# A change to a kernel

A Trainium2 kernel in raw Bass. Each change is traced through the code before it is run; then its result is given, and at the end why.

## The inputs

From the reference program:

~~~python
kernel_name = 'mk_decoder_postln_d1_seqx_r8_d3d1ed'
~~~

The reference program's inputs, by name, type and shape:

~~~text
x: float32 [64, 64, 256]
ctx_2048: float32 [64, 64, 256]
L0_attn_qkv_w: float32 [768, 256]
L0_attn_qkv_b: float32 [768]
L0_attn_out_w: float32 [256, 256]
L0_attn_out_b: float32 [256]
L0_attn_alibi_slopes: float32 [16]
L0_xattn_Wh: float32 [2, 128, 128]
L0_xattn_wg_w: float32 [256, 256]
L0_xattn_wo_w: float32 [256, 256]
L0_xattn_gn_gamma: float32 [256]
L0_xattn_gn_beta: float32 [256]
L0_ffn_gate_w: float32 [64, 256]
L0_ffn_experts_w1: float32 [64, 176, 256]
L0_ffn_experts_w2: float32 [64, 256, 176]
L0_ffn_shared_gate_up: float32 [704, 256]
L0_ffn_shared_down: float32 [256, 352]
~~~

## The kernel

This version passes the check below. Parts that the changes do not touch are left out, as marked.

~~~python
from contextlib import ExitStack
import math
import numpy as np
import concourse.bass as bass
from concourse import mybir
F32 = mybir.dt.float32
BF16 = mybir.dt.bfloat16
I32 = mybir.dt.int32
U32 = mybir.dt.uint32
ACT = mybir.ActivationFunctionType
ALU = mybir.AluOpType
AX = mybir.AxisListType.X
P = 128
B, S, D = 64, 64, 256
T = B * S
NT = T // P
# ... lines 17 to 19 left out
E, I, K = 64, 176, 6
# ... lines 21 to 33 left out
ORD = NT + 1
# ... lines 35 to 44 left out
def decoder_layer(nc, a, out):
    listd = nc.dram_tensor("expert_rows", ((BLOCKS + 1) * P, ROW), F32, kind="Internal").ap()
    yd = nc.dram_tensor("expert_results", (T * K, D), F32, kind="Internal").ap()
    with ExitStack() as ctx:
# ... lines 49 to 55 left out
        def ev(name, t):
            n = PER_TILE.get(name, 1)
            return sem(name), (t + 1 + CREDIT) * n
        def paged(step, t):
            return sem("page_steps"), (t + CREDIT) * len(PAGE) + PAGE.index(step) + 1
        def clipped(name, t):
            return ev(name, min(t, NT - 1) if isinstance(t, int) else t)
# ... lines 63 to 67 left out
        def tiles(eng, lags, ways=2):
            deep = -(-max(l for l, _ in lags) // ways) * ways
            for s in range(deep):
                for l, f in lags:
                    if s - l >= 0:
                        f((s - l) // ways, (s - l) % ways)
            with eng.Fori(0, (NT - deep) // ways) as i:
                for r in range(ways):
                    for l, f in lags:
                        f(i + (deep + r - l) // ways, (r - l) % ways)
            for s in range(NT, NT + deep):
                for l, f in lags:
                    if 0 <= s - l < NT:
                        f((s - l) // ways, (s - l) % ways)
# ... lines 82 to 154 left out
        places = const("places", a["places"], [P, NT, K])
# ... lines 156 to 166 left out
        xall = sb("xall", [P, NT, D])
        arena = sb("arena", [P, NT * 2 * P + 10816])
# ... lines 169 to 175 left out
        xtall = part([NT, 2, P])
# ... lines 177 to 190 left out
        for name in ("ln1", "gn", "ln2", "ln3"):
# ... lines 192 to 194 left out
        shift = {(name, u): (sb(f"{name}_nm{u}", [P, 1]), sb(f"{name}_sh{u}", [P, 1]))
                 for name in ("ln1", "gn", "ln2", "ln3") for u in range(2)}
        for u in range(2):
            ln["ln3", 2 + u] = ln["gn", u]
            shift["ln3", 2 + u] = shift["gn", u]
# ... lines 200 to 219 left out
        wsum, winv = (sb(n, [P, NT]) for n in ("wsum", "winv"))
        weights = sb("weights", [P, NT, K])
        pair_ve, pair_nm, pair_rs, pair_sh = ([sb(f"pair_{n}{u}", [P, 2]) for u in range(2)] for n in ("ve", "nm", "rs", "sh"))
        fill, after, offset, need, jump, base, place, current = (
            sb(n, [P, E]) for n in ("fill", "after", "offset", "need", "jump", "base", "place", "current"))
        pages = [sb(f"pages{u}", [P, E]) for u in range(2)]
        taken_pages = part([NT, E])
# ... lines 227 to 232 left out
        taken_of, is_taken, count_of, nth = (spare[1][0:E, i * NT:(i + 1) * NT] for i in range(4))
        page_list, starts = (spare[1][0:E, 4 * NT + i * ORD:4 * NT + (i + 1) * ORD] for i in range(2))
        pages_of = spare[1][0:E, 4 * NT + 2 * ORD:4 * NT + 2 * ORD + E]
        cum_t = spare[1][0:E, 4 * NT + 2 * ORD + E:4 * NT + 2 * ORD + E + 1]
        hits, hit_pages = (prob[u][0:E].rearrange("p h n -> p (h n)").rearrange("p (o t) -> p o t", o=NT) for u in range(2))
# ... lines 238 to 261 left out
        x_used[0] = NT * 2 * P
# ... lines 263 to 287 left out
        ps_taken = psum[0:E, 4, 0:2 * NT].rearrange("p (t c) -> p t c", c=2)
# ... lines 289 to 311 left out
        def two(stage):
            return lambda k, u: stage(2 * k + u // 2, u % 2)
# ... lines 314 to 325 left out
        def _(sp):
# ... lines 327 to 346 left out
            tiles(sp, [(0, load_a), (0, fill), (6, load_b)])
# ... lines 348 to 351 left out
            tiles(sp, [(0, load_c)], ways=4)
            prime(sp, "out_st0", "out_st1", "out_st2", "out_st3")
            sp.wait_ge(*ev("zw_ready", NT - 1))
# ... lines 355 to 380 left out
            tiles(sp, [(0, load_e)], ways=4)
        @block.tensor
        def _(pe):
# ... lines 384 to 485 left out
                q.then_inc(sem("mxt_ready"), 1)
            def b_scores(k, u):
                t = 2 * k + u
                pe.wait_ge(*ev("mxt_evac", t))
                pe.wait_ge(*ld("cbt_ld", k, u))
                pe.wait_ge(*clipped("s_read", t + 6))
                pe.wait_ge(*ev("a_kept", t - 1))
                for h in range(RH):
                    for b in range(2):
                        own = slice(b * S, (b + 1) * S)
                        q = pe.matmul(ps_a[own, h, :], cbt[u][:, h, own], mxt[u][:, h, own], start=True, stop=True)
                q.then_inc(sem("a_added"), 1)
            tiles(pe, [(0, project_v), (0, project_qk), (7, b_scores), (5, b_transpose), (1, prob_transpose(0)), (6, b_mix),
                       (3, out_project), (0, scores), (1, prob_transpose(1)), (2, out_transpose), (1, attend)])
            pe.wait_ge(*ev("ln1_sum", NT - 1))
            pe.wait_ge(sem("late_consts"), n_late)
            pe.wait_ge(*ev("a_kept", NT - 1))
            for h in range(RH):
                q = pe.matmul(ps_ad[:, h, :], pair[:], adiag[:, h, :], start=True, stop=True)
            q.then_inc(sem("ad_ready"), 1)
            pe.wait_ge(sem("abd_done"), 2)
            def c_z_gate(k, u):
                t = 4 * k + u
                pe.wait_ge(*ld("cn_ld", k, u))
                pe.wait_ge(*ev("w_evac", t - 1))
                for h in range(RH):
                    q = pe.matmul(ps_z[:, h, :], cn[u][:, h * P:(h + 1) * P], abd[:, h, :], start=True, stop=True)
                for m in range(2):
                    for c in range(2):
                        q = pe.matmul(ps_w[:, m, :], wg[:, c, m * P:(m + 1) * P], slot(xtall, t)[:, c, :],
                                      start=c == 0, stop=c == 1)
                q.then_inc(sem("zw_ready"), 1)
            def c_out(k, u):
                t = 2 * k + u
                pe.wait_ge(*ev("z_evac", t))
                pe.wait_ge(*ev("gn_done", t - 1))
                for h in range(RH):
                    q = pe.matmul(ps_co[:, h * P:(h + 1) * P], zt[u][:, h, :], wh[:, h, :], start=True, stop=True)
                q.then_inc(sem("co_ready"), 1)
            def c_transpose(k, u):
                t = 2 * k + u
                pe.wait_ge(*ev("gn_done", t))
                pe.wait_ge(*ev("yt_done", t - 1))
                for c in range(2):
                    q = pe.transpose(ps_ct[:, c, :], ln["gn", u][5][:, c * P:(c + 1) * P], ident[:])
                q.then_inc(sem("ct_ready"), 1)
            def c_project(k, u):
                t = 2 * k + u
                pe.wait_ge(*ev("gt_done", t))
                pe.wait_ge(*ev("xsh_done", t - 4))
                for c in range(2):
                    q = pe.matmul(ps_cr, gt[u][:, c, :], wo[:, c, :], start=c == 0, stop=c == 1)
                q.then_inc(sem("cr_ready"), 1)
            def x2_transpose(k, u):
                t = 4 * k + u
                pe.wait_ge(*ev("ln2_done", t))
                pe.wait_ge(*ev("x2t_evac", t - 1))
                for c in range(2):
                    q = pe.transpose(ps_x2t[:, c, :], row[u][:, c * P:(c + 1) * P], ident[:])
                q.then_inc(sem("x2t_ready"), 1)
            def router(k, u):
                t = 2 * k + u
                pe.wait_ge(*ev("x2t_evac", t))
                pe.wait_ge(*ev("rank_read", t - 1))
                for c in range(2):
                    q = pe.matmul(ps_lg, x2t[u][:, c, :], wgate[:, c, :], start=c == 0, stop=c == 1)
                q.then_inc(sem("lg_ready"), 1)
            def ranks(k, u):
                t = 2 * k + u
                pe.wait_ge(*ev("mask_done", t))
                for ps, w in ((ps_before, tri), (ps_total, ones)):
                    q = pe.matmul(ps, w[:], chosen[u][:], start=True, stop=True)
                q.then_inc(sem("rank_ready"), 1)
            def shared_up(g):
                ps = (ps_g, ps_u)[g]
                def stage(k, u):
# ... lines 562 to 567 stand in the diff
                            col = g * SH + SE[m]
                            q = pe.matmul(ps[:, m, :], sgu[:, c, col:col + P], x2t[u][:, c, :],
                                          start=c == 0, stop=c == 1)
                    q.then_inc(sem("gu_ready"), 1)
                return stage
            def shared_down(k, u):
                t = 2 * k + u
                pe.wait_ge(*ev("sh_done", t))
                pe.wait_ge(*ev("xsh_done", t - 1))
                pe.wait_ge(*clipped("ln2_sum", t + 3))
# ... lines 578 to 586 stand in the diff
            q.then_inc(sem("taken_ready"), 1)
            pe.wait_ge(sem("pages_done"), 1)
            pe.matmul(ps_start, tri_f[0:E, 0:E], pages_of, start=True, stop=True)
            pe.matmul(ps_cum, pages_of, tri_f[0:E, 0:E + 1], start=True, stop=True).then_inc(sem("cum_ready"), 1)
            pe.wait_ge(sem("own_b_done"), 1)
            pe.matmul(ps_exp, ones_f[0:E, :], before_b, start=True, stop=True)
            pe.matmul(ps_first, starts, own_b, start=True, stop=True).then_inc(sem("first_ready"), 1)
            pe.wait_ge(sem("page_list_done"), 2)
            pe.matmul(ps_page, page_list, own_b, start=True, stop=True).then_inc(sem("page_ready"), 1)
            pe.wait_ge(sem("found_done"), 1)
            pe.matmul(ps_order, ones_f[0:ORD, :], found, start=True, stop=True).then_inc(sem("order_ready"), 1)
            pe.wait_ge(sem("tables"), 1)
            def b_down(k, u):
                q = 2 * k + u
                pe.wait_ge(*quad("silu_done", q))
                pe.wait_ge(*quad("y_evac", q - 1))
                for v in range(4):
                    pe.matmul(ps_uy[:, v, :], uhm[:, 4 * u + v, :], uw[:, 4 * u + v, 2 * (IM + IQ) + D:UW],
                              start=True, stop=False)
                for v in range(4):
                    own = slice(v % 2 * IQ, v % 2 * IQ + IR)
                    m = pe.matmul(ps_uy[:, v, :], uhr[own, 2 * u + v // 2, :], uw[own, 4 * u + v, 2 * (IM + IQ):2 * (IM + IQ) + D],
                                  start=False, stop=True)
                m.then_inc(sem("y_ready"), 1)
            def b_up(k, u):
                q = 2 * k + u
                pe.wait_ge(*quad("ux_evac", q))
                pe.wait_ge(*quad("silu_done", q - 1))
                pe.wait_ge(*ev("w_copied", q))
                for j in range(2):
                    for c in range(2):
                        for h in range(2):
                            v = 2 * j + h
                            m = pe.matmul(ps_hr[h * IQ:(h + 1) * IQ, j * P:(j + 1) * P],
                                          uw[:, 4 * u + v, c * (IM + IQ) + IM:(c + 1) * (IM + IQ)],
                                          uxt[:, 8 * u + 2 * v + c, :], start=c == 0, stop=c == 1)
                m.then_inc(sem("h_ready"), 1)
                for v in range(4):
                    for c in range(2):
                        m = pe.matmul(ps_hm[:, v * P:(v + 1) * P], uw[:, 4 * u + v, c * (IM + IQ):c * (IM + IQ) + IM],
                                      uxt[:, 8 * u + 2 * v + c, :], start=c == 0, stop=c == 1)
                m.then_inc(sem("h_ready"), 1)
            def b_x_t(k, u):
                q = 2 * k + u
                pe.wait_ge(sem(f"ur_ld{u}"), 64 * (k + 1))
                pe.wait_ge(*quad("ux_evac", q - 1))
                for v in range(4):
                    for c in range(2):
                        m = pe.transpose(ps_ux[:, v // 2, (2 * (v % 2) + c) * P:(2 * (v % 2) + c + 1) * P],
                                         ur[:, 4 * u + v, c * P:(c + 1) * P], ident[:])
                m.then_inc(sem("ux_ready"), 1)
            quads(pe, [(3, b_down), (2, b_up), (1, b_x_t)])
        @block.scalar
        def _(act):
            load_consts(act, "qkv_consts", qkv_consts[1:])
            load_consts(act, "bias_consts", bias_consts)
            act.preload_act_table(ACT.Exp)
            credit(act, "v_evac", "ln1_done", "gn_done", "ln2_done", "ln3_done", "q_evac", "exp_done", "pt_evac", "ot_evac", "xbt_evac", "z_evac", "w_evac", "yt_done",
                   "x2t_evac", "lg_evac", "ntop_done", "wexp_done", "tope_done", "th_done",
                   "silu_done", "y_evac")
            act.wait_ge(sem("qkv_consts"), n_qkv)
            act.activation(bqs[:], bqk[:, 0:2], ACT.Copy, scale=float(HD) ** -0.5).then_inc(sem("bqs_done"), 1)
            act.wait_ge(sem("bqs_done"), 1)
            act.wait_ge(sem("vbd_zeroed"), 6)
            def load_xt(k, u):
                t = 2 * k + u
                if not isinstance(t, int) or t >= 2:
                    act.wait_ge(*ev("qk_ready", t - 2))
                    load(act, xt[u][:], a["x_t"][:, bass.ds(t * P, P)].rearrange("(c p) n -> p c n", p=P), f"xt_ld{u}")
            def norm_apply(name, t, u, src, dst=None):
                act.wait_ge(*ev(name + "_rstd", t))
                _, _, _, _, rs, y = ln[name, u]
                act.activation(y[:] if dst is None else dst, src, ACT.Identity, bias=shift[name, u][1][:],
                               scale=rs[:]).then_inc(sem(name + "_done"), 1)
            def apply1(k, u):
                act.wait_ge(*ev("xb_kept", 2 * k + u - 2))
# ... lines 663 to 693 left out
                    q = act.activation(vbd[u][own].rearrange("p b (g a d) -> p b g a d", a=2, d=VD)[:, :, :, par, 0:HD],
                                       ps_v[own].rearrange("p b (g d) -> p b g d", d=HD), ACT.Copy)
                q.then_inc(sem("v_evac"), 1)
            def ot_evac(k, u):
                t = 2 * k + u
                act.wait_ge(*ev("ot_ready", t))
                act.wait_ge(*ev("r_ready", t - 2))
                for c in range(2):
                    q = act.activation(ot[u][:, c, :], ps_ot[:, c, :], ACT.Identity, bias=bv[:, c:c + 1])
                q.then_inc(sem("ot_evac"), 1)
            def xbt_evac(k, u):
                t = 2 * k + u
                act.wait_ge(*ev("xbt_ready", t))
                act.activation(slot(xtall, t), ps_bt, ACT.Copy).then_inc(sem("xbt_evac"), 1)
            tiles(act, [(2, v_evac), (3, exps), (2, q_evac), (7, xbt_evac), (3, pt_evac(0)), (0, load_xt), (6, apply1),
                        (3, pt_evac(1)), (4, ot_evac)])
            act.wait_ge(sem("late_consts"), n_late)
            def z_evac(k, u):
                t = 2 * k + u
                act.wait_ge(*ev("zw_ready", t))
                act.wait_ge(*ev("co_ready", t - 2))
                act.activation(zt[u][:], ps_z, ACT.Copy).then_inc(sem("z_evac"), 1)
            def w_evac(k, u):
                t = 2 * k + u
                act.wait_ge(*ev("zw_ready", t))
                act.wait_ge(*ev("gt_done", t - 2))
                act.activation(wt[u][:], ps_w, ACT.Relu).then_inc(sem("w_evac"), 1)
            def group_apply(k, u):
                t = 2 * k + u
                act.wait_ge(*ev("ct_ready", t - 2))
                act.wait_ge(*ev("pair_done", t))
                act.activation(ln["gn", u][5][:], ps_co, ACT.Identity, bias=pair_sh[u][:, 0:1],
                               scale=pair_rs[u][:, 0:1]).then_inc(sem("gn_done"), 1)
            def apply2(k, u):
                t = 4 * k + u
                act.wait_ge(*ev("scattered", t - 4))
                act.wait_ge(*ev("xsh_done", t - 4))
                act.activation(row[u][:, D + K:ROW], slot(places, t), ACT.Copy)
                act.wait_ge(*ev("pair_done", t + 2))
                own = u % 2
                act.activation(row[u][:, 0:D], ln["ln2", u % 2][0][:], ACT.Identity, bias=pair_sh[own][:, 1:2],
                               scale=pair_rs[own][:, 1:2]).then_inc(sem("ln2_done"), 1)
            def scale_shift(k, u):
                t = 2 * k + u
                act.wait_ge(*ev("ct_ready", t))
                act.wait_ge(*ev("gt_done", t - 2))
                for c in range(2):
                    q = act.activation(yt[u][:, c, :], ps_ct[:, c, :], ACT.Identity, bias=beta[:, c:c + 1],
                                       scale=gamma[:, c:c + 1])
                q.then_inc(sem("yt_done"), 1)
            def x2t_evac(k, u):
                t = 2 * k + u
                act.wait_ge(*ev("x2t_ready", t))
                act.wait_ge(*ev("gu_ready", t - 2))
                act.activation(x2t[u][:], ps_x2t, ACT.Copy).then_inc(sem("x2t_evac"), 1)
            def lg_evac(k, u):
                t = 2 * k + u
                act.wait_ge(*ev("lg_ready", t))
                act.wait_ge(*ev("rest_done", t - 2))
                act.activation(lg[u][:, 0:E], ps_lg, ACT.Copy).then_inc(sem("lg_evac"), 1)
            def top6_negative(k, u):
                t = 2 * k + u
                act.wait_ge(*ev("top_done", t))
                act.wait_ge(*ev("wexp_done", t - 2))
                act.activation(ntop[u][:], top[u][:, 0:1], ACT.Copy, scale=-1.0).then_inc(sem("ntop_done"), 1)
            def w_exp(k, u):
                t = 2 * k + u
                act.wait_ge(*ev("ntop_done", t))
                act.activation(slot(weights, t), top[u][:, 0:K], ACT.Exp, bias=ntop[u][:],
                               accum_out=wsum[:, bass.ds(t, 1)]).then_inc(sem("wexp_done"), 1)
            def top6_float(k, u):
                t = 4 * k + u
                act.wait_ge(*ev("topi_done", t))
                act.activation(row[u][:, D:D + K], topi[u % 2][:, 0:K], ACT.Copy).then_inc(sem("tope_done"), 1)
            def th_g(k, u):
                t = 2 * k + u
# ... lines 770 to 778 stand in the diff
            def load_rows(k, u, *pages_of_two):
                q = 2 * k + u
                act.wait_ge(*ev("ux_ready", q - 2))
                act.wait_ge(*ev("uplace_done", q - 2))
                settle(act)
                for v in range(4):
                    word = pages_of_two[v // 2]
                    page = word >> 8 if v % 2 else word & 255
                    act.dma_start(ur[:, 4 * u + v, :], listd[bass.ds(page * P, P), :]).then_inc(sem(f"ur_ld{u}"), 16)
            def y_evac(k, u):
                act.wait_ge(*ev("y_ready", 2 * k + u))
                act.wait_ge(sem(f"y_out{u}"), 64 * k + 16)
                act.activation(uy[:, 4 * u:4 * u + 2, :], ps_uy[:, 0:2, :], ACT.Copy)
                act.activation(uy[:, 4 * u + 2:4 * u + 4, :], ps_uy[:, 2:4, :], ACT.Copy).then_inc(sem("y_evac"), 1)
            def silu(k, u):
                q = 2 * k + u
                act.wait_ge(*ev("y_ready", q - 2))
                act.wait_ge(*half("h_ready", q, 0))
                act.activation(uhr[:, 2 * u:2 * u + 2, :], ps_hr.rearrange("p (b n) -> p b n", b=2), ACT.Silu)
                act.wait_ge(*half("h_ready", q, 1))
                act.activation(uhm[:, 4 * u:4 * u + 4, :], ps_hm.rearrange("p (b n) -> p b n", b=4), ACT.Silu)\
                   .then_inc(sem("silu_done"), 1)
            quads(act, [(0, load_rows), (3, y_evac), (2, silu)], (load_rows,), order, 2, 1 << 16)
            def apply3(k, u):
                act.wait_ge(*stored("out_st", k, u))
                norm_apply("ln3", 4 * k + u, u, ln["ln3", u][0][:])
            def store_e(k, u):
                t = 4 * k + u
                act.wait_ge(*ev("ln3_done", t))
                act.dma_start(out[rows(t), :], ln["ln3", u][5][:]).then_inc(sem(f"out_st{u}"), 16)
            tiles(act, [(0, apply3), (0, store_e)], ways=4)
            for u in range(4):
                act.wait_ge(sem(f"out_st{u}"), 16 * (NT // 4 + 1))
        @block.gpsimd
        def _(pool):
            pool.memset(eps[:, 0:1], LN_EPS).then_inc(sem("pool_const"), 1)
            pool.memset(eps[:, 1:2], GN_EPS).then_inc(sem("pool_const"), 1)
            pool.memset(mhalf[:], -0.5).then_inc(sem("pool_const"), 1)
            pool.memset(minus[:], -1.0).then_inc(sem("pool_const"), 1)
            for h in range(2):
                pool.dma_start(junk[0:1, 12 + h:13 + h], a["ident"][0:1, h:h + 1]).then_inc(sem(f"y_out{h}"), 16)
            pool.wait_ge(sem("pool_const"), 4)
            credit(pool, "xnb_done", "ln1_rstd", "ln3_rstd", "scattered", "ln1_var", "ln3_var", "ln1_pow", "ln3_pow",
                   "pair_pow")
            pool.wait_ge(sem("first_consts"), n_first)
            def rstd(name, col, ways=2):
                def stage(k, u):
                    t = ways * k + u
                    _, _, mv, ve, rs, _ = ln[name, u]
                    pool.wait_ge(*ev(name + "_mv", t))
                    pool.tensor_tensor(ve[:], mv[:, 1:2], eps[:, col:col + 1], ALU.add).then_inc(sem(name + "_var"), 1)
                    pool.wait_ge(*ev(name + "_var", t))
                    pool.wait_ge(*ev(name + "_done", t - ways))
                    pool.tensor_tensor(rs[:], ve[:], mhalf[:], ALU.pow)
                    nm, sh_ = shift[name, u]
                    pool.tensor_tensor(nm[:], mv[:, 0:1], minus[:], ALU.mult).then_inc(sem(name + "_pow"), 1)
                    pool.wait_ge(*ev(name + "_pow", t))
                    pool.tensor_tensor(sh_[:], nm[:], rs[:], ALU.mult).then_inc(sem(name + "_rstd"), 1)
                return stage
            def add_bias(k, u):
                t = 2 * k + u
                pool.wait_ge(*ld("xn_ld", k, u))
                pool.wait_ge(*ev("ln1_sum", t - 2))
                pool.tensor_tensor(xnb[u][:], xn[u][:], bout[:], ALU.add).then_inc(sem("xnb_done"), 1)
            tiles(pool, [(0, add_bias), (2, rstd("ln1", 0))])
            pool.wait_ge(sem("filled"), 16 * 2 * NT)
            def pair_rstd(t, u):
                pool.wait_ge(*clipped("gn_ve", t))
                pool.wait_ge(*ev("ln2_ve", t - 2))
                pool.wait_ge(*ev("gn_done", t - 2))
                pool.wait_ge(*ev("ln2_done", t - 4))
                pool.tensor_tensor(pair_rs[u][:], pair_ve[u][:], mhalf[:].to_broadcast([P, 2]), ALU.pow)\
                    .then_inc(sem("pair_pow"), 1)
            def pair(k, u):
                pair_rstd(4 * k + u, u % 2)
            def scatter(k, u):
                t = 4 * k + u
                if isinstance(t, int) and NT - 4 <= t <= NT - 3:
# ... lines 857 to 867 left out
            tiles(pool, [(1, pair), (5, scatter), (6, scatter_end)], ways=4)
# ... lines 869 to 878 left out
            tiles(pool, [(0, rstd("ln3", 0, 4))], ways=4)
        @block.vector
        def _(dve):
# ... lines 882 to 892 left out
            credit(dve, "k_evac", "s_read", "max_done", "centred", "rinv_done", "o_norm", "ln1_sum",
# ... lines 894 to 896 left out
                   "rank_read", "dest_done", "sg_done", "sh_done", "xsh_done", "xb_kept", "a_kept", "ux_evac", "w_copied",
# ... lines 898 to 905 left out
            def norm_stats(name, t, u, src, ways=2):
                norm_sums(name, t, u, src)
                norm_mean(name, t, u, ways)
            def norm_sums(name, t, u, src):
                dve.bn_stats(ln[name, u][1][:], src).then_inc(sem(name + "_stat"), 1)
            def norm_mean(name, t, u, ways=2):
                _, st, mv, _, _, _ = ln[name, u]
                dve.wait_ge(*ev(name + "_stat", t))
                dve.wait_ge(*ev(name + "_done", t - ways))
# ... lines 915 to 979 left out
            tiles(dve, [(0, k_evac), (7, keep_a), (6, mxt_evac), (0, softmax), (3, residual1), (1, o_inverse), (3, sums1), (1, o_norm),
# ... lines 981 to 1005 left out
            def pair_in(name, col, ahead):
                def stage(k, u):
                    t = 4 * k + u
                    own = (u + ahead) % 2
                    mv = ln[name, u % 2][2]
                    dve.wait_ge(*ev(name + "_mv", t))
                    dve.wait_ge(*ev("pair_pow", t + ahead - 2))
                    dve.tensor_scalar(pair_ve[own][:, col:col + 1], mv[:, 1:2], (GN_EPS, LN_EPS)[col], None, ALU.add)\
                       .then_inc(sem(name + "_ve"), 1)
                    dve.wait_ge(*ev("pair_done", t + ahead - 2))
                    dve.tensor_scalar(pair_nm[own][:, col:col + 1], mv[:, 0:1], -1.0, None, ALU.mult)\
                       .then_inc(sem(name + "_nm"), 1)
                return stage
# ... lines 1019 to 1023 left out
            def pair_shift(k, u):
                pair_product(4 * k + u, u % 2)
            def group_sums(k, u):
                t = 2 * k + u
                dve.wait_ge(*ev("co_ready", t))
                norm_sums("gn", t, u, ps_co)
            def group_mean(k, u):
                norm_mean("gn", 2 * k + u, u)
            def gated(k, u):
                t = 2 * k + u
                dve.wait_ge(*ev("yt_done", t))
                dve.wait_ge(*ev("w_evac", t))
                dve.wait_ge(*ev("cr_ready", t - 2))
                dve.tensor_tensor(gt[u][:], yt[u][:], wt[u][:], ALU.mult).then_inc(sem("gt_done"), 1)
            def residual2(k, u):
                t = 2 * k + u
                r = ln["ln2", u][0]
# ... lines 1041 to 1043 left out
            def sums2(k, u):
                t = 2 * k + u
                dve.wait_ge(*ev("ln2_sum", t))
                norm_sums("ln2", t, u, ln["ln2", u][0][:])
            def mean2(k, u):
                norm_mean("ln2", 2 * k + u, u)
            def top6(k, u):
                t = 2 * k + u
                dve.wait_ge(*ev("lg_evac", t))
                dve.wait_ge(*ev("wexp_done", t - 2))
                settle(dve)
                dve.max(top[u][:], lg[u][:, 0:E]).then_inc(sem("top_done"), 1)
            def top6_only(k, u):
                t = 2 * k + u
                dve.wait_ge(*ev("top_done", t))
                dve.tensor_copy(topm[u][:, 0:K], top[u][:, 0:K]).then_inc(sem("topm_done"), 1)
            def top6_index(k, u):
                t = 2 * k + u
                dve.wait_ge(*ev("top_done", t))
                settle(dve)
                dve.max_index(topi[u][:], top[u][:], lg[u][:, 0:E]).then_inc(sem("topi_done"), 1)
            def top6_out(k, u):
                t = 2 * k + u
                dve.wait_ge(*ev("topm_done", t))
                settle(dve)
                dve.match_replace(rest[u][:], topm[u][:], lg[u][:], -HUGE).then_inc(sem("rest_done"), 1)
            def top6_mask(k, u):
                t = 2 * k + u
                dve.wait_ge(*ev("rest_done", t))
                dve.wait_ge(*ev("rank_ready", t - 2))
                dve.tensor_scalar(chosen[u][:], rest[u][:, 0:E], -HUGE / 2, None, ALU.is_le).then_inc(sem("mask_done"), 1)
            def page_offsets(k, u):
                t = 2 * k + u
                dve.wait_ge(*ev("rank_ready", t))
                dve.wait_ge(*paged("filled", t - 1))
                dve.tensor_tensor(offset[:], ps_before, fill[:], ALU.add)
                dve.tensor_tensor(after[:], ps_total, fill[:], ALU.add).then_inc(sem("rank_read"), 1)
            def page_need(k, u):
                dve.wait_ge(*ev("rank_read", 2 * k + u))
                dve.tensor_scalar(need[:], after[:], float(P), float(P), ALU.is_gt, ALU.mult).then_inc(sem("page_steps"), 1)
            def page_start(k, u):
                t = 2 * k + u
                dve.wait_ge(*paged("need", t))
                dve.tensor_tensor_scan(pages[u][:], ones_f[:], need[:], pages[1 - u][:, E - 1:E], ALU.mult, ALU.add)                   .then_inc(sem("page_steps"), 1)
            def page_filled(k, u):
                dve.tensor_tensor(fill[:], after[:], need[:], ALU.subtract).then_inc(sem("page_steps"), 1)
            def page_beyond(k, u):
                if isinstance(k, int) and NT - 3 <= 2 * k + u <= NT - 2:
                    pair_product(2 * k + u + 3, (u + 1) % 2)
                dve.wait_ge(*paged("start", 2 * k + u))
                dve.scalar_tensor_tensor(jump[:], offset[:], float(CHOSEN + P), pages[u][:], ALU.is_ge, ALU.mult)                   .then_inc(sem("page_steps"), 1)
            def page_taken(k, u):
                t = 2 * k + u
                dve.scalar_tensor_tensor(slot(taken_pages, t), after[:], float(P), pages[u][:], ALU.is_gt, ALU.mult)                   .then_inc(sem("page_steps"), 1)
            def page_base(k, u):
                t = 2 * k + u
                dve.wait_ge(*paged("beyond", t))
                dve.scalar_tensor_tensor(base[:], current[:], float(P), jump[:], ALU.add, ALU.max).then_inc(sem("page_steps"), 1)
            def page_place(k, u):
                dve.wait_ge(*paged("base", 2 * k + u))
                dve.tensor_tensor(place[:], offset[:], base[:], ALU.add).then_inc(sem("page_steps"), 1)
            def page_moved(k, u):
                t = 2 * k + u
                dve.wait_ge(*paged("taken", t))
                dve.tensor_tensor(current[:], current[:], slot(taken_pages, t), ALU.max).then_inc(sem("page_steps"), 1)
            def page_top(k, u):
                dve.wait_ge(*paged("place", 2 * k + u))
                settle(dve)
                dve.max(top_place[:], place[:]).then_inc(sem("page_steps"), 1)
            def destinations(k, u):
                t = 4 * k + u
                dve.wait_ge(*paged("top", t))
                dve.wait_ge(*ev("scattered", t - 4))
                dve.tensor_scalar(dest[u][:], top_place[:, 0:K], float(-CHOSEN - P), None, ALU.add).then_inc(sem("dest_done"), 1)
            def shared_gate(k, u):
                t = 2 * k + u
                dve.wait_ge(*ev("th_done", t))
                dve.wait_ge(*ev("sh_done", t - 2))
                dve.scalar_tensor_tensor(sg[u], th[u], 1.0, ps_g, ALU.add, ALU.mult).then_inc(sem("sg_done"), 1)
            def shared_mul(k, u):
                t = 2 * k + u
                dve.wait_ge(*ev("sg_done", t))
                dve.wait_ge(*ev("gu_ready", t))
                dve.wait_ge(*ev("sd_ready", t - 2))
                dve.scalar_tensor_tensor(sh[u], sg[u], 0.5, ps_u, ALU.mult, ALU.mult).then_inc(sem("sh_done"), 1)
            def add_shared(k, u):
                t = 4 * k + u
# ... lines 1131 to 1143 stand in the diff
                steps[0] += 1
                q.then_inc(sem("tab"), 1)
                dve.wait_ge(sem("tab"), steps[0])
            dve.wait_ge(sem("taken_ready"), 1)
            done(dve.tensor_copy(taken_of, ps_taken[:, :, 0]))
            done(dve.tensor_scalar(is_taken, taken_of, 0.0, None, ALU.is_gt))
            done(dve.tensor_tensor_scan(count_of, ones_f[0:E, 0:NT], is_taken, 0.0, ALU.mult, ALU.add))
            dve.tensor_scalar(pages_of, count_of[:, NT - 1:NT].to_broadcast([E, E]), 1.0, None, ALU.add)               .then_inc(sem("pages_done"), 1)
            done(dve.tensor_tensor(nth, count_of, is_taken, ALU.mult))
            done(dve.tensor_tensor(hits, iota_e[0:E, 1:ORD].unsqueeze(2).to_broadcast([E, NT, NT]),
                                   nth.unsqueeze(1).to_broadcast([E, NT, NT]), ALU.is_equal))
            dve.wait_ge(sem("cum_ready"), 1)
            done(dve.tensor_copy(starts, ps_start[:, 0:ORD]))
            done(dve.tensor_tensor(cum_t, starts[:, 0:1], pages_of[:, 0:1], ALU.add))
            done(dve.tensor_scalar(before_b, iota_b[0:E, :], cum_t, None, ALU.is_ge))
            dve.scalar_tensor_tensor(own_b, iota_b[0:E, :], starts[:, 0:1], before_b, ALU.is_ge, ALU.subtract)               .then_inc(sem("own_b_done"), 1)
            done(dve.tensor_tensor(hit_pages, hits, taken_of.unsqueeze(1).to_broadcast([E, NT, NT]), ALU.mult))
            done(dve.tensor_reduce(page_list[:, 1:ORD], hit_pages, AX, ALU.add))
            dve.tensor_scalar(page_list[:, 1:ORD], page_list[:, 1:ORD], float(-SPARE * P), None, ALU.add)               .then_inc(sem("page_list_done"), 1)
            dve.tensor_scalar(page_list[:, 0:1], iota_p[0:E, 0:1], float(P), float(-SPARE * P), ALU.mult, ALU.add)               .then_inc(sem("page_list_done"), 1)
            dve.wait_ge(sem("first_ready"), 1)
            done(dve.tensor_tensor(within, iota_b[0:ORD, :], ps_first, ALU.subtract))
            dve.wait_ge(sem("page_ready"), 1)
            dve.scalar_tensor_tensor(found, within, iota_p[0:ORD, 0:1], ps_page, ALU.is_equal, ALU.mult)               .then_inc(sem("found_done"), 1)
            done(dve.tensor_copy(first[:], ps_cum[0:1, :]))
            done(dve.tensor_scalar(quarter[:, 0:1], ps_cum[0:1, E:E + 1], 7.0, None, ALU.add))
            done(dve.tensor_scalar(units_n[:], quarter[:, 0:1], 3, None, ALU.arith_shift_right))
            done(dve.tensor_scalar(looped_n[:], units_n[:], -2.0, None, ALU.add))
            done(dve.tensor_scalar(of_block[:], ps_exp[0:1, :], float(E - 1), None, ALU.min))
            of_group = of_block[:].rearrange("p (g f) -> p f g", f=4)
            done(dve.memset(packed_f[:], 0.0))
            for f in (3, 2, 1):
                done(dve.tensor_tensor(steps_f[:], of_group[:, f, :], of_group[:, 0, :], ALU.subtract))
                done(dve.scalar_tensor_tensor(packed_f[:], packed_f[:], 4.0, steps_f[:], ALU.mult, ALU.add))
            done(dve.scalar_tensor_tensor(packed_f[:], packed_f[:], float(E), of_group[:, 0, :], ALU.mult, ALU.add))
            done(dve.tensor_copy(packed[:], packed_f[:]))
            dve.wait_ge(sem("order_ready"), 1)
# ... lines 1181 to 1186 stand in the diff
            def ux_evac(k, u):
                q = 2 * k + u
                dve.wait_ge(*ev("ux_ready", q))
                dve.wait_ge(*half("h_ready", q - 2, 1))
                for b in range(2):
                    m = dve.tensor_copy(uxt[:, 8 * u + 4 * b:8 * u + 4 * b + 4, :],
                                        ps_ux[:, b, :].rearrange("p (c n) -> p c n", c=4))
                m.then_inc(sem("ux_evac"), 1)
            def place_mul(k, u, group):
                dve.wait_ge(sem(f"ur_ld{u}"), 64 * (k + 1))
                dve.wait_ge(*ev("uplaces_done", 2 * k + u - 1))
                for v in range(4):
                    e = expert_of(group, v)
                    m = dve.scalar_tensor_tensor(uplace[:, v, :], ur[:, 4 * u + v, D:D + K], iota_e[:, bass.ds(e, 1)],
                                                 ur[:, 4 * u + v, D + K:ROW], ALU.is_equal, ALU.mult)
                m.then_inc(sem("uplace_done"), 1)
            def copy_weights(k, u, group):
                dve.wait_ge(*ev("y_ready", 2 * k + u - 2))
                for v in range(4):
                    e = expert_of(group, v)
                    dve.wait_ge(sem("w_ld"), 16 * e + 16)
                    dve.tensor_copy(uw[:, 4 * u + v, :], ring[:, bass.ds(e & (WS - 1), 1), :].rearrange("p a n -> p (a n)"))\
                       .then_inc(sem("w_copied"), 1)
            def place_sum(k, u):
                q = 2 * k + u
                dve.wait_ge(*ev("uplace_done", q))
                dve.wait_ge(*ev("udest_done", q - 2))
                dve.tensor_reduce(uplace_s[u][:], uplace[:], AX, ALU.add).then_inc(sem("uplaces_done"), 1)
            def place_int(k, u):
                dve.wait_ge(*ev("uplaces_done", 2 * k + u))
                dve.wait_ge(sem(f"y_out{u}"), 64 * k + 16)
                dve.tensor_scalar(udest[u][:], uplace_s[u][:], float(NOWHERE), None, ALU.add)\
                   .then_inc(sem("udest_done"), 1)
            quads(dve, [(2, ux_evac), (1, place_mul), (1, place_sum), (1, copy_weights), (2, place_int)],
                  (copy_weights, place_mul), packed)
            def add_slot(j):
                def stage(k, u):
                    t = 4 * k + u
                    r = ln["ln3", u][0]
                    if j == 0:
                        dve.wait_ge(*ld("y6_ld", k, u))
                        dve.wait_ge(*ev("ln3_done", t - 4))
                    else:
                        dve.wait_ge(sem(f"e_chain{u % 2}"), (K - 1) * (2 * k + u // 2) + j)
                    dve.scalar_tensor_tensor(r[:], y6[u][:, j, :], weights[:, bass.ds(t, 1), j:j + 1]
                                             .rearrange("p a k -> p (a k)"), r[:] if j else slot(xall, t),
                                             ALU.mult, ALU.add)\
                       .then_inc(sem(f"e_chain{u % 2}" if j < K - 1 else "ln3_sum"), 1)
                return stage
            def sums3(k, u):
                dve.wait_ge(*ev("ln3_sum", 4 * k + u))
                norm_sums("ln3", 4 * k + u, u, ln["ln3", u][0][:])
            def mean3(k, u):
                norm_mean("ln3", 4 * k + u, u, 4)
            tiles(dve, [(2, sums3), (0, add_slot(0)), (1, add_slot(3)), (2, mean3), (0, add_slot(1)), (1, add_slot(4)),
                        (0, add_slot(2)), (1, add_slot(5))], ways=4)
def _shape_constants():
    p = np.arange(P)
    q, k = p[:, None] % S, np.arange(S)[None, :]
    seen = k <= q
    gam = (np.float32(1) - np.float32(2) ** (-5 - np.arange(RH, dtype=np.float32))).astype(np.float32)
    expo = (k - np.arange(S)[:, None]).astype(np.float32)
    dec = np.where(expo[None] <= 0, gam[:, None, None] ** expo[None], 0).astype(np.float32)
    dec = dec / np.sqrt(dec.sum(-1))[:, None, :] / np.sqrt(np.float32(D // RH))
    dec_t = np.tile(dec.transpose(2, 0, 1), (2, 1, 1))
    tok = np.arange(NT)[None, :, None] * P + p[:, None, None]
    return {
        "ident": np.eye(P),
        "k_parity": np.stack([(p // HD) % 2 == 0, (p // HD) % 2 == 1], 1),
        "rel": np.where(seen, k - q, 0),
        "causal": np.where(seen, 0.0, -1e9),
        "decay_t": dec_t,
        "pair": p[:, None] % S == p[None, :] % S,
        "tri": p[:, None] < p[None, :],
        "iota_b": np.broadcast_to(np.arange(BW), (P, BW)),
        "iota_p": p[:, None],
# ... lines 1263 to 1307 left out
~~~

## The check

Each version is built for the chip and then run in the instruction-level simulator with its race detector on. The run must end, and the outputs must be finite and agree with the reference within bounds. A version can fail by a data race, a semaphore race, a deadlock, NaN or inf, wrong values, a read of memory that it has not written, or a refusal by the build. The simulator fills memory that was never written with NaN and refuses most reads of bytes that still belong to an earlier tile.

## Change 1, to the kernel above

~~~diff
--- before.py
+++ after.py
@@ -562,6 +562,8 @@
                     t = 2 * k + u
                     if g == 0:
                         pe.wait_ge(*ev("x2t_evac", t))
+                        pe.wait_ge(*ev("sg_done", t - 1))
+                    else:
                         pe.wait_ge(*ev("sh_done", t - 1))
                     for m in range(SC):
                         for c in range(2):
@@ -578,9 +580,9 @@
                 for m in range(SC):
                     q = pe.matmul(ps_sd, sh[u][:, m, :], sdn[:, m, :], start=m == 0, stop=m == SC - 1)
                 q.then_inc(sem("sd_ready"), 1)
-            tiles(pe, [(0, c_z_gate), (4, two(ranks)), (0, two(c_out)), (2, two(c_project)), (1, two(c_transpose)), (3, x2_transpose),
-                       (4, two(shared_up(0))), (3, two(router)), (4, two(shared_up(1))),
-                       (5, two(shared_down))], ways=4)
+            tiles(pe, [(0, c_z_gate), (4, two(ranks)), (2, two(c_project)), (3, x2_transpose), (0, two(c_out)),
+                       (1, two(c_transpose)), (3, two(router)), (4, two(shared_up(0))), (5, two(shared_down)),
+                       (4, two(shared_up(1)))], ways=4)
             pe.wait_ge(*paged("taken", NT - 1))
             for t in range(NT):
                 q = pe.matmul(ps_taken[:, t, :], taken_pages[:, t, :], ident[:, 0:2], start=True, stop=True)
@@ -770,9 +772,9 @@
                 act.wait_ge(*half("gu_ready", t, 0))
                 act.wait_ge(*ev("sg_done", t - 2))
                 act.activation(th[u], ps_g, ACT.Tanh, scale=0.5).then_inc(sem("th_done"), 1)
-            tiles(act, [(4, two(top6_negative)), (0, two(z_evac)), (4, two(w_exp)), (4, top6_float), (0, two(w_evac)),
-                        (1, two(group_apply)), (3, apply2), (1, two(scale_shift)), (3, two(x2t_evac)), (3, two(lg_evac)),
-                        (4, two(th_g))], ways=4)
+            tiles(act, [(3, apply2), (0, two(z_evac)), (1, two(group_apply)), (4, two(top6_negative)), (3, two(x2t_evac)),
+                        (4, top6_float), (0, two(w_evac)), (1, two(scale_shift)), (3, two(lg_evac)), (4, two(th_g)),
+                        (4, two(w_exp))], ways=4)
             act.preload_act_table(ACT.Silu)
             act.wait_ge(sem("tables"), 1)
             act.wait_ge(*ev("scattered", NT - 1))
@@ -1131,13 +1133,13 @@
                 dve.wait_ge(*ev("sd_ready", t))
                 dve.wait_ge(*ev("ln2_done", t))
                 dve.tensor_tensor(slot(xall, t), ps_sd, row[u][:, 0:D], ALU.add).then_inc(sem("xsh_done"), 1)
-            tiles(dve, [(5, two(shared_gate)), (6, add_shared), (5, two(shared_mul)), (4, two(page_offsets)),
-                        (4, two(page_need)), (4, two(page_start)), (4, two(page_filled)), (1, pair_shift),
-                        (4, two(page_beyond)), (4, two(page_taken)), (4, two(page_base)), (4, two(page_place)),
-                        (4, two(page_moved)), (4, two(page_top)), (0, two(group_sums)),
-                        (2, two(residual2)), (4, destinations), (0, two(group_mean)), (2, two(sums2)),
-                        (0, pair_in("gn", 0, 0)), (2, two(mean2)), (1, two(gated)), (2, pair_in("ln2", 1, 2)),
-                        (3, two(top6)), (3, two(top6_only)), (3, two(top6_index)), (3, two(top6_out)),
+            tiles(dve, [(1, pair_shift), (6, add_shared), (5, two(shared_gate)), (4, two(page_offsets)),
+                        (4, two(page_need)), (4, two(page_start)), (5, two(shared_mul)), (4, two(page_filled)),
+                        (4, two(page_beyond)), (4, two(page_taken)), (2, two(residual2)), (4, two(page_base)),
+                        (2, two(sums2)), (4, two(page_place)), (2, two(mean2)), (0, two(group_sums)),
+                        (2, pair_in("ln2", 1, 2)), (0, two(group_mean)), (4, two(page_moved)),
+                        (4, two(page_top)), (0, pair_in("gn", 0, 0)), (3, two(top6)), (4, destinations),
+                        (3, two(top6_only)), (3, two(top6_index)), (3, two(top6_out)), (1, two(gated)),
                         (3, two(top6_mask))], ways=4)
             steps = [0]
             def done(q):
@@ -1181,6 +1183,7 @@
             done(dve.tensor_scalar(order_f[:], ps_order[0:1, :], 1.0 / P, float(SPARE), ALU.mult, ALU.add))
             by_two = order_f[:].rearrange("p (g f) -> p f g", f=2)
             done(dve.scalar_tensor_tensor(order[:], by_two[:, 1, :], 256.0, by_two[:, 0, :], ALU.mult, ALU.add))
+            dve.wait_ge(*ev("wexp_done", NT - 1))
             done(dve.reciprocal(winv[:], wsum[:]))
             done(dve.tensor_tensor(weights[:], weights[:], winv[:].unsqueeze(2).to_broadcast([P, NT, K]), ALU.mult))
             dve.sem_inc(sem("tables"), 1)
~~~

### Trace

1. The hunks in order.
 - Hunk 1: PE `shared_up(g)`. g=0 now waits `x2t_evac(t)` and `sg_done(t-1)`, and g=1 waits `sh_done(t-1)`. Touches ps_g, ps_u, x2t, `gu_ready`.
 - Hunk 2: PE stage list of the C loop reordered; lags unchanged.
 - Hunk 3: ACT stage list reordered; `apply2` first, `w_exp` last.
 - Hunk 4: DVE stage list reordered; `pair_shift` first, `pair_in("ln2")` before `pair_in("gn")`, `gated` near the end.
 - Hunk 5: DVE wait on `wexp_done(NT-1)` before `reciprocal(winv, wsum)`.

2. Hunk 1, ps_g. Up0(t) overwrites ps_g, whose readers for t-1 are ACT `th_g` and DVE `shared_gate`. `shared_gate(t-1)` waits `th_done(t-1)` and increments `sg_done`, so `sg_done(t-1)` covers both. ps_u's reader is `shared_mul`, and its `sh_done(t-1)` is now awaited by up1(t), the writer. x2t for up1 was covered by up0's wait earlier on the in-order PE.

3. Could PE write ps_g while DVE still reads ps_u in the same bank? The allocation is left out. The old code let up1(t) write ps_u with no wait between it and ACT's `th_g(t)` read of ps_g, released by `half("gu_ready", t, 0)`. The PSUM page makes a concurrent access to one bank and quadrant an error, so a shared bank would already have collided there. Sizes agree: with zw, co, ct, cr/sd, x2t, lg/ranks, g and u as groups, eight banks suffice. No conflict is shown.

4. `gu_ready` parity: PE emits up0(s-4), down(s-5), up1(s-4). Increments still alternate g0, g1, so half 0 of tile t means ps_g. For t=0, `sg_done(-1)` is met by the credit; the DVE credit list names "sg_done" and "sh_done".

5. Hunk 2, deadlock. At step s a stage of lag l treats tile s-l. PE waits:
 - z: w_evac(s-1) and the `cn_ld` load of tile s. ranks: mask_done(s-4). project: gt_done(s-2), xsh_done(s-6). x2T: ln2_done(s-3), x2t_evac(s-4).
 - c_out: z_evac(s), gn_done(s-1). cT: gn_done(s-1), yt_done(s-2). router: x2t_evac(s-3), rank_read(s-4).
 - up0: x2t_evac(s-4), sg_done(s-5). down: sh_done(s-5), xsh_done(s-6), ln2_sum(s-2). up1: sh_done(s-5).

6. DVE step s against these.
 - `pair_shift(s-1)` needs Pool's pair(s-1), fed by gn_ve(s-1) and ln2_ve(s-3), both DVE step s-1, and gn_done(s-3), ln2_done(s-5), both ACT step s-2.
 - `add_shared(s-6)` needs down at PE step s-1, fed by sh_done(s-6) and ln2_sum(s-3), both DVE step s-1.
 - `shared_gate(s-5)` needs th_g at ACT step s-1, whose inputs are PE step s-1 and older.
 - `page_offsets(s-4)` needs ranks in PE step s. Ahead of it stands only z, on w_evac(s-1) and its `cn_ld` load.
 - `residual2(s-2)` needs project in PE step s; it waits xsh_done(s-6), incremented by `add_shared`, already earlier in this DVE step.
 - `group_sums(s)` needs c_out, behind x2T on ln2_done(s-3). That is ACT's `apply2`, waiting pair_done(s-1), from this step's first DVE stage. c_out's gn_done(s-1) needs the same pair.
 - `top6(s-3)` needs lg_evac in ACT step s, behind scale_shift on ct_ready(s-1) and router on rank_read(s-4); DVE issued `page_offsets` earlier.
 - `gated(s-1)` needs yt_done(s-1), in the same ACT step before lg_evac.
 Every arrow runs backwards, so the middle trips have no cycle.

7. First and last trips. Stages outside 0..NT-1 drop out. At DVE step NT+1, `page_beyond` with t=NT-3 calls pair_product(NT); Pool's pair_rstd(NT) needs ln2_ve(NT-2) and gn_done(NT-2), DVE and ACT step NT or earlier. The printed scatter condition starts with t=NT-4 at Pool step NT+1; its destination comes from DVE step NT. Its body is left out. No inversion appears.

8. PSUM protection depending on order. ps_z(t) is guarded by w_evac(t-1), since ACT still issues z_evac before w_evac at the same lag and ScalarE is strict FIFO, and also by c_out(t-1)'s z_evac(t-1) wait, earlier on PE. ps_lg(t) is guarded by x2t_evac(t), one ACT step after lg_evac(t-1). ps_cr(t): gt_done(t) comes from `gated` at DVE step t+1, still after `residual2(t-1)` in that step. For cr/sd sharing, down(s-5) waits ln2_sum(s-2), and project at s+1 waits xsh_done(s-5). Ranks(t) follows lg_evac(t) through mask_done(t). All hold.

9. Hunk 3, SBUF reuse. topi[u] has no `tope_done` wait in `top6_index(t)`. However, top6(t) waits lg_evac(t), ACT step t+3, and `top6_float(t-2)` is ACT step t+2, so the read is complete. top[u] is protected by wexp_done(t-2). ln["ln2"][0] is read by apply2(t-2), ACT step t+1; residual2(t) needs cr_ready(t), behind the previous step's x2T wait on ln2_done(t-2). Pair_rs and pair_sh are overwritten only after Pool waits gn_done(t-2) and ln2_done(t-4).

10. Row reuse: apply2(t) waits scattered(t-4) and xsh_done(t-4). PE's transpose read of t-4 precedes x2t_evac(t-4), ACT step t-1. This closes.

11. Hunk 4, the page chain. Order stays need, start, filled, beyond, taken, base, place, moved, top, so `paged` counts keep their meaning if PAGE lists them so (left out; relative order is unchanged). The stages slotted between do not touch fill, need, after, offset or current. `page_filled` relies on `page_start` having waited for need, which still precedes it. top_place is read by `destinations` before the next step's `page_top`.

12. Does swapping the two `pair_in` stages break pair_product's read of pair_nm? Its waits are in lines left out. Separate `gn_nm` and `ln2_nm` increments exist, and both `pair_in` stages finish in step s-1; pair_shift of step s waits on a Pool result. A product that waited only for ln2_nm would lose an order here. The vector page warns that a same-engine read after write is not safe without a semaphore. This is the chief unseen point, without evidence of a fault.

13. Hunk 5. Previously w_exp(NT-1) preceded th_g(NT-1) on ACT, so th_done implied wsum was ready. Now w_exp is last. The new wait covers the reciprocal and the weights product, and both read bytes written by w_exp. w_exp(NT-1) itself waits only ntop_done(NT-1), and ACT reaches it before waiting `tables`, so no cycle forms.

14. After the loop, PE has passed down(NT-1), hence sh_done(NT-1), before touching ps_taken. ACT's late w_exp reads only SBUF, so ps_taken meets no new reader.

15. Forecast: the riskiest new access is the earlier rewrite of ps_g while ps_u is still read. `dve.wait_ge(*ev("th_done", t))` ahead of the sg_done increment closes the data side, and the old overlap supports separate banks. The moved w_exp is closed by `dve.wait_ge(*ev("wexp_done", NT - 1))`. A pass is expected, with residual doubt in pair_product's unseen waits.

Verdict before the run: it passes the check (chance of passing: 85 in 100).

### Result

The version passed the check. It also gave the right result on a Trainium2 chip.

## Why change 1 passed

A near version failed with a data race:

~~~text
RaceCondition: Single-core race (core 0)
READ(wsum) without proper synchronization with prior op WRITE(wsum) which is Activation instruction #805, but this READ is only synchronized with Activation instructions through #804.
Prior Instruction I-3571 : ACT Activation wait:S[ntop_done]>=38 out=[dt.float32@weights_set+186:[[192, 128], [1, 6]], dt.float32@wsum_set+31:[[32, 128], [1, 1]]] in=[dt.float32@top1_set:[[8, 128], [1, 6]], dt.float32@ntop1_set:[[1, 128], [1, 1]], 1, 0] func=ActivationFunctionType.Exp  update:S[wexp_done]++1
[cut]
~~~

From that version to this one:

~~~diff
--- before.py
+++ after.py
@@ -1184,4 +1184,5 @@
             by_two = order_f[:].rearrange("p (g f) -> p f g", f=2)
             done(dve.scalar_tensor_tensor(order[:], by_two[:, 1, :], 256.0, by_two[:, 0, :], ALU.mult, ALU.add))
+            dve.wait_ge(*ev("wexp_done", NT - 1))
             done(dve.reciprocal(winv[:], wsum[:]))
             done(dve.tensor_tensor(weights[:], weights[:], winv[:].unsqueeze(2).to_broadcast([P, NT, K]), ALU.mult))
~~~

The place most likely to break is the moved `w_exp`. It writes `slot(weights, t)` and `accum_out=wsum[:, bass.ds(t, 1)]`. In the kernel before the change it stood ahead of `two(th_g)` in ACT's stage list, so a wait that depended on the last `th_done` also covered the last `w_exp`. Change 1 puts `(4, two(w_exp))` last. After that, `shared_gate`'s `th_done` wait proves only the instructions up to `th_g`, and the path to `dve.reciprocal(winv[:], wsum[:])` no longer covers the last exponential.

The near version's message shows this. The READ of wsum is ordered only through Activation #804, while the write is #805: an Exp writing `wsum_set+31` and `weights_set+186`, the last tile of NT = 32, and incrementing `wexp_done`.

The one line that differs, `dve.wait_ge(*ev("wexp_done", NT - 1))`, makes DVE wait for that increment before both `reciprocal` and the weights product. It cannot deadlock: the last `w_exp` needs `ntop_done`, and ACT reaches it before `act.wait_ge(sem("tables"), 1)`.

The rule comes from the message: a read on one engine must be synchronized with another engine's prior write itself, not only with the instructions before it, here by the completed `wexp_done` increment. The PSUM page agrees that an increment attached to an engine instruction fires on its completion.

The trace in hindsight. Step 13 decided it, and named the lost `th_done` cover and the wait that replaces it.

Step 9 holds where it says of the buffer `ln["ln2"][0]` that "residual2(t) needs cr_ready(t), behind the previous step's x2T wait on ln2_done(t-2)". In the new PE list project for tile t runs at step t+2 and x2_transpose for t-2 at step t+1.



Step 3 rested on left-out allocation and a guess at eight banks; step 7 on scatter's left-out body; step 11 on the left-out PAGE; step 12 on `pair_product`'s left-out waits. The pass settles these for the checker, and the correct chip result does not prove the absence of a rare PSUM collision.

To carry over. When a stage is moved later in one engine's list, look for readers on other engines that were covered only by a later instruction's semaphore, and check that they now wait on the moved stage's own increment or on that of a compute instruction that still follows it on that engine, especially after the last trip.
